# Attention pipeline schedule: the q/k normalising product moves from GpSimd to VectorE, with the front and slot order adjusted and GpSimd's front steps rewritten to match

A Trainium2 kernel in raw Bass, reviewed for correctness before it was run.

## The reference

~~~python
import numpy as np
import jax
import jax.numpy as jnp
def _softmax(x, axis=-1):
    return jax.nn.softmax(x, axis=axis)
def _gelu(x):
    return jax.nn.gelu(x, approximate=True)
def _silu(x):
    return jax.nn.silu(x)
def _sigmoid(x):
    return jax.nn.sigmoid(x)
def _layernorm(x, axis=-1, eps=1e-05):
    m = jnp.mean(x, axis=axis, keepdims=True)
    v = jnp.var(x, axis=axis, keepdims=True)
    return (x - m) / jnp.sqrt(v + eps)
def _scatter_add(tgt, idx, src, axis=0):
    return tgt.at[idx].add(src)
def _segment_sum(src, seg, n):
    return jax.ops.segment_sum(src, seg, n)
kernel_name = 'mk_sandwich_d1_jaxref_r8_da9002'
def setup_inputs(seed: int=0):
    np.random.seed(seed)
    _w = jnp.asarray
    def _L0_attn_setup():
        import jax, jax.numpy as jnp
        import numpy as np
        B, S, D = (2, 256, 256)
        HQK, HV, HD = (16, 32, 128)
        K = 4
        CHUNK = 64
        EPS = 1e-06
        def _rmsnorm(x, eps=EPS):
            return x * jax.lax.rsqrt(jnp.mean(x * x, axis=-1, keepdims=True) + eps)
        def _chunk_gated_delta_rule(q, k, v, g, beta):
            inv = HD ** (-0.5)
            q = _rmsnorm(q) * inv
            k = _rmsnorm(k) * inv
            tr = lambda t: jnp.swapaxes(t, 1, 2).astype(jnp.float32)
            q, k, v = (tr(q), tr(k), tr(v))
            g, beta = (tr(g), tr(beta))
            Bq, H, S0 = (q.shape[0], q.shape[1], q.shape[2])
            pad = -S0 % CHUNK
            if pad:
                pz4 = [(0, 0), (0, 0), (0, pad), (0, 0)]
                q, k, v = (jnp.pad(q, pz4), jnp.pad(k, pz4), jnp.pad(v, pz4))
                pz3 = [(0, 0), (0, 0), (0, pad)]
                g, beta = (jnp.pad(g, pz3), jnp.pad(beta, pz3))
            Sp = S0 + pad
            NC = Sp // CHUNK
            q = q * HD ** (-0.5)
            v_beta = v * beta[..., None]
            k_beta = k * beta[..., None]
            rs = lambda t: t.reshape(Bq, H, NC, CHUNK, -1)
            q, k, v, k_beta, v_beta = (rs(q), rs(k), rs(v), rs(k_beta), rs(v_beta))
            g = jnp.cumsum(g.reshape(Bq, H, NC, CHUNK), axis=-1)
            tril = jnp.tril(jnp.ones((CHUNK, CHUNK), bool))
            stril = jnp.tril(jnp.ones((CHUNK, CHUNK), bool), -1)
            decay = jnp.where(tril, jnp.exp(g[..., :, None] - g[..., None, :]), 0.0)
            M = jnp.where(stril, jnp.einsum('bhncd,bhnmd->bhncm', k_beta, k) * decay, 0.0)
            eye = jnp.eye(CHUNK, dtype=q.dtype)
            T = jax.scipy.linalg.solve_triangular(eye + M, jnp.broadcast_to(eye, M.shape), lower=True)
            v_c = jnp.einsum('bhnij,bhnjd->bhnid', T, v_beta)
            k_cumdecay = jnp.einsum('bhnij,bhnjd->bhnid', T, k_beta * jnp.exp(g)[..., None])
            def step(state, inp):
                q_i, k_i, v_i, g_i, dec_i, kcd_i = inp
                attn = jnp.einsum('bhcd,bhed->bhce', q_i, k_i) * dec_i
                v_new = v_i - jnp.einsum('bhcd,bhde->bhce', kcd_i, state)
                out_i = jnp.einsum('bhcd,bhde->bhce', q_i * jnp.exp(g_i)[..., None], state) + jnp.einsum('bhce,bhed->bhcd', attn, v_new)
                g_last = g_i[..., -1]
                state = state * jnp.exp(g_last)[..., None, None] + jnp.einsum('bhcd,bhce->bhde', k_i * jnp.exp(g_last[..., None] - g_i)[..., None], v_new)
                return (state, out_i)
            mv = lambda t: jnp.moveaxis(t, 2, 0)
            init = jnp.zeros((Bq, H, HD, HD), q.dtype)
            _, out = jax.lax.scan(step, init, (mv(q), mv(k), mv(v_c), mv(g), mv(decay), mv(k_cumdecay)))
            out = jnp.moveaxis(out, 0, 2).reshape(Bq, H, Sp, HD)[:, :, :S0]
            return jnp.swapaxes(out, 1, 2)
        key = jax.random.key(seed)
        ks = jax.random.split(key, 8)
        qkvz_dim = (2 * HQK + 2 * HV) * HD
        ba_dim = 2 * HV
        conv_dim = (2 * HQK + HV) * HD
        f32 = jnp.float32
        return {'x': jax.random.normal(ks[0], (B, S, D), f32), 'W_qkvz': jax.random.normal(ks[1], (qkvz_dim, D), f32) * 0.02, 'W_ba': jax.random.normal(ks[2], (ba_dim, D), f32) * 0.02, 'conv_w': jax.random.normal(ks[3], (conv_dim, K), f32) * 0.3, 'dt_bias': jnp.ones((HV,), f32), 'A_log': jax.random.uniform(ks[4], (HV,), f32, minval=0.0, maxval=2.0), 'norm_w': jnp.ones((HD,), f32), 'W_out': jax.random.normal(ks[5], (D, HV * HD), f32) * 0.02}
    _L0_attn_in = _L0_attn_setup()
    def _L0_ffn_setup():
        import jax, jax.numpy as jnp
        import numpy as np
        D_MODEL = 256
        D_HIDDEN = 176
        NUM_SHARED = 2
        NUM_ROUTED = 32
        TOP_K = 6
        def _expert_apply(xf, w1, b1, w2, b2):
            return jnp.maximum(xf @ w1 + b1, 0.0) @ w2 + b2
        key = jax.random.key(seed)
        ks = jax.random.split(key, 11)
        d, h = (D_MODEL, D_HIDDEN)
        s1 = 1.0 / np.sqrt(d)
        s2 = 1.0 / np.sqrt(h)
        x = jax.random.normal(ks[0], (2, 256, d), dtype=jnp.float32)
        sw1 = jax.random.uniform(ks[1], (NUM_SHARED, d, h), jnp.float32, -s1, s1)
        sb1 = jax.random.uniform(ks[2], (NUM_SHARED, h), jnp.float32, -s1, s1)
        sw2 = jax.random.uniform(ks[3], (NUM_SHARED, h, d), jnp.float32, -s2, s2)
        sb2 = jax.random.uniform(ks[4], (NUM_SHARED, d), jnp.float32, -s2, s2)
        rw1 = jax.random.uniform(ks[5], (NUM_ROUTED, d, h), jnp.float32, -s1, s1)
        rb1 = jax.random.uniform(ks[6], (NUM_ROUTED, h), jnp.float32, -s1, s1)
        rw2 = jax.random.uniform(ks[7], (NUM_ROUTED, h, d), jnp.float32, -s2, s2)
        rb2 = jax.random.uniform(ks[8], (NUM_ROUTED, d), jnp.float32, -s2, s2)
        router_w = jax.random.uniform(ks[9], (d, NUM_ROUTED), jnp.float32, -s1, s1)
        router_b = jax.random.uniform(ks[10], (NUM_ROUTED,), jnp.float32, -s1, s1)
        return {'x': x, 'sw1': sw1, 'sb1': sb1, 'sw2': sw2, 'sb2': sb2, 'rw1': rw1, 'rb1': rb1, 'rw2': rw2, 'rb2': rb2, 'router_w': router_w, 'router_b': router_b}
    _L0_ffn_in = _L0_ffn_setup()
    _d = {'L0_attn_x': _L0_attn_in['x'], 'L0_attn_W_qkvz': _L0_attn_in['W_qkvz'], 'L0_attn_W_ba': _L0_attn_in['W_ba'], 'L0_attn_conv_w': _L0_attn_in['conv_w'], 'L0_attn_dt_bias': _L0_attn_in['dt_bias'], 'L0_attn_A_log': _L0_attn_in['A_log'], 'L0_attn_norm_w': _L0_attn_in['norm_w'], 'L0_attn_W_out': _L0_attn_in['W_out'], 'L0_ffn_sw1': _L0_ffn_in['sw1'], 'L0_ffn_sb1': _L0_ffn_in['sb1'], 'L0_ffn_sw2': _L0_ffn_in['sw2'], 'L0_ffn_sb2': _L0_ffn_in['sb2'], 'L0_ffn_rw1': _L0_ffn_in['rw1'], 'L0_ffn_rb1': _L0_ffn_in['rb1'], 'L0_ffn_rw2': _L0_ffn_in['rw2'], 'L0_ffn_rb2': _L0_ffn_in['rb2'], 'L0_ffn_router_w': _L0_ffn_in['router_w'], 'L0_ffn_router_b': _L0_ffn_in['router_b']}
    _x0 = _d['L0_attn_x']
    _d['L0_attn_x'] = jax.random.normal(jax.random.fold_in(jax.random.key(seed), 1), (4, 256, 256), dtype=_x0.dtype)
    del _x0
    return _d
def reference(L0_attn_x, L0_attn_W_qkvz, L0_attn_W_ba, L0_attn_conv_w, L0_attn_dt_bias, L0_attn_A_log, L0_attn_norm_w, L0_attn_W_out, L0_ffn_sw1, L0_ffn_sb1, L0_ffn_sw2, L0_ffn_sb2, L0_ffn_rw1, L0_ffn_rb1, L0_ffn_rw2, L0_ffn_rb2, L0_ffn_router_w, L0_ffn_router_b):
    def _L0_attn_ref(x, W_qkvz, W_ba, conv_w, dt_bias, A_log, norm_w, W_out):
        import jax, jax.numpy as jnp
        import numpy as np
        B, S, D = (2, 256, 256)
        HQK, HV, HD = (16, 32, 128)
        K = 4
        CHUNK = 64
        EPS = 1e-06
        def _rmsnorm(x, eps=EPS):
            return x * jax.lax.rsqrt(jnp.mean(x * x, axis=-1, keepdims=True) + eps)
        def _chunk_gated_delta_rule(q, k, v, g, beta):
            inv = HD ** (-0.5)
            q = _rmsnorm(q) * inv
            k = _rmsnorm(k) * inv
            tr = lambda t: jnp.swapaxes(t, 1, 2).astype(jnp.float32)
            q, k, v = (tr(q), tr(k), tr(v))
            g, beta = (tr(g), tr(beta))
            Bq, H, S0 = (q.shape[0], q.shape[1], q.shape[2])
            pad = -S0 % CHUNK
            if pad:
                pz4 = [(0, 0), (0, 0), (0, pad), (0, 0)]
                q, k, v = (jnp.pad(q, pz4), jnp.pad(k, pz4), jnp.pad(v, pz4))
                pz3 = [(0, 0), (0, 0), (0, pad)]
                g, beta = (jnp.pad(g, pz3), jnp.pad(beta, pz3))
            Sp = S0 + pad
            NC = Sp // CHUNK
            q = q * HD ** (-0.5)
            v_beta = v * beta[..., None]
            k_beta = k * beta[..., None]
            rs = lambda t: t.reshape(Bq, H, NC, CHUNK, -1)
            q, k, v, k_beta, v_beta = (rs(q), rs(k), rs(v), rs(k_beta), rs(v_beta))
            g = jnp.cumsum(g.reshape(Bq, H, NC, CHUNK), axis=-1)
            tril = jnp.tril(jnp.ones((CHUNK, CHUNK), bool))
            stril = jnp.tril(jnp.ones((CHUNK, CHUNK), bool), -1)
            decay = jnp.where(tril, jnp.exp(g[..., :, None] - g[..., None, :]), 0.0)
            M = jnp.where(stril, jnp.einsum('bhncd,bhnmd->bhncm', k_beta, k) * decay, 0.0)
            eye = jnp.eye(CHUNK, dtype=q.dtype)
            T = jax.scipy.linalg.solve_triangular(eye + M, jnp.broadcast_to(eye, M.shape), lower=True)
            v_c = jnp.einsum('bhnij,bhnjd->bhnid', T, v_beta)
            k_cumdecay = jnp.einsum('bhnij,bhnjd->bhnid', T, k_beta * jnp.exp(g)[..., None])
            def step(state, inp):
                q_i, k_i, v_i, g_i, dec_i, kcd_i = inp
                attn = jnp.einsum('bhcd,bhed->bhce', q_i, k_i) * dec_i
                v_new = v_i - jnp.einsum('bhcd,bhde->bhce', kcd_i, state)
                out_i = jnp.einsum('bhcd,bhde->bhce', q_i * jnp.exp(g_i)[..., None], state) + jnp.einsum('bhce,bhed->bhcd', attn, v_new)
                g_last = g_i[..., -1]
                state = state * jnp.exp(g_last)[..., None, None] + jnp.einsum('bhcd,bhce->bhde', k_i * jnp.exp(g_last[..., None] - g_i)[..., None], v_new)
                return (state, out_i)
            mv = lambda t: jnp.moveaxis(t, 2, 0)
            init = jnp.zeros((Bq, H, HD, HD), q.dtype)
            _, out = jax.lax.scan(step, init, (mv(q), mv(k), mv(v_c), mv(g), mv(decay), mv(k_cumdecay)))
            out = jnp.moveaxis(out, 0, 2).reshape(Bq, H, Sp, HD)[:, :, :S0]
            return jnp.swapaxes(out, 1, 2)
        Bq, Sq, _ = x.shape
        ratio = HV // HQK
        mixed_qkvz = jnp.einsum('bsd,od->bso', x, W_qkvz)
        mixed_ba = jnp.einsum('bsd,od->bso', x, W_ba)
        qkvz = mixed_qkvz.reshape(Bq, Sq, HQK, 2 * HD + 2 * ratio * HD)
        ba = mixed_ba.reshape(Bq, Sq, HQK, 2 * ratio)
        q = qkvz[..., :HD]
        k = qkvz[..., HD:2 * HD]
        v = qkvz[..., 2 * HD:(2 + ratio) * HD].reshape(Bq, Sq, HV, HD)
        z = qkvz[..., (2 + ratio) * HD:].reshape(Bq, Sq, HV, HD)
        b = ba[..., :ratio].reshape(Bq, Sq, HV)
        a = ba[..., ratio:].reshape(Bq, Sq, HV)
        qkv = jnp.concatenate([q.reshape(Bq, Sq, -1), k.reshape(Bq, Sq, -1), v.reshape(Bq, Sq, -1)], axis=-1)
        conv_dim = qkv.shape[-1]
        xc = jnp.swapaxes(qkv, 1, 2)
        yc = jax.lax.conv_general_dilated(xc, conv_w[:, None, :], (1,), [(K - 1, 0)], feature_group_count=conv_dim)
        qkv = jax.nn.silu(jnp.swapaxes(yc, 1, 2))
        d_qk = HQK * HD
        q = qkv[..., :d_qk].reshape(Bq, Sq, HQK, HD)
        k = qkv[..., d_qk:2 * d_qk].reshape(Bq, Sq, HQK, HD)
        v = qkv[..., 2 * d_qk:].reshape(Bq, Sq, HV, HD)
        beta = jax.nn.sigmoid(b)
        g = -jnp.exp(A_log) * jax.nn.softplus(a + dt_bias)
        q = jnp.repeat(q, ratio, axis=2)
        k = jnp.repeat(k, ratio, axis=2)
        core = _chunk_gated_delta_rule(q, k, v, g, beta)
        h = core.astype(jnp.float32)
        h = h * jax.lax.rsqrt(jnp.mean(h * h, axis=-1, keepdims=True) + EPS)
        h = norm_w * h * jax.nn.silu(z.astype(jnp.float32))
        out = jnp.einsum('bsf,df->bsd', h.reshape(Bq, Sq, HV * HD), W_out)
        return out
    def _L0_ffn_ref(x, sw1, sb1, sw2, sb2, rw1, rb1, rw2, rb2, router_w, router_b):
        import jax, jax.numpy as jnp
        import numpy as np
        D_MODEL = 256
        D_HIDDEN = 176
        NUM_SHARED = 2
        NUM_ROUTED = 32
        TOP_K = 6
        def _expert_apply(xf, w1, b1, w2, b2):
            return jnp.maximum(xf @ w1 + b1, 0.0) @ w2 + b2
        B, S, d = x.shape
        flat = x.reshape(-1, d)
        T = flat.shape[0]
        def sh_body(acc, p):
            w1, b1, w2, b2 = p
            return (acc + _expert_apply(flat, w1, b1, w2, b2), None)
        shared_out, _ = jax.lax.scan(sh_body, jnp.zeros_like(flat), (sw1, sb1, sw2, sb2))
        shared_out = shared_out / NUM_SHARED
        logits = flat @ router_w + router_b
        probs = jax.nn.softmax(logits, axis=-1)
        topk_p, topk_i = jax.lax.top_k(probs, TOP_K)
        topk_p = topk_p / jnp.sum(topk_p, axis=-1, keepdims=True)
        gates = jnp.zeros((T, NUM_ROUTED), dtype=flat.dtype)
        gates = gates.at[jnp.arange(T)[:, None], topk_i].add(topk_p)
        def r_body(acc, p):
            w1, b1, w2, b2, g = p
            return (acc + g[:, None] * _expert_apply(flat, w1, b1, w2, b2), None)
        routed_out, _ = jax.lax.scan(r_body, jnp.zeros_like(flat), (rw1, rb1, rw2, rb2, gates.T))
        return (shared_out + routed_out).reshape(B, S, d)
    x = L0_attn_x
    x = x + _layernorm(_L0_attn_ref(_layernorm(x, axis=-1), L0_attn_W_qkvz, L0_attn_W_ba, L0_attn_conv_w, L0_attn_dt_bias, L0_attn_A_log, L0_attn_norm_w, L0_attn_W_out), axis=-1)
    x = x + _layernorm(_L0_ffn_ref(_layernorm(x, axis=-1), L0_ffn_sw1, L0_ffn_sb1, L0_ffn_sw2, L0_ffn_sb2, L0_ffn_rw1, L0_ffn_rb1, L0_ffn_rw2, L0_ffn_rb2, L0_ffn_router_w, L0_ffn_router_b), axis=-1)
    return x
_drawn_inputs = setup_inputs
def setup_inputs(seed=0):
    import zlib
    import numpy as np
    out = dict(_drawn_inputs(seed))
    spreads = {'L0_attn_dt_bias': (1.0, 0.2), 'L0_attn_norm_w': (1.0, 0.2)}
    factors = {'L0_ffn_rb1': 3.221}
    for name, (base, spread) in spreads.items():
        noise = np.random.default_rng([zlib.crc32(name.encode()), seed]).standard_normal(out[name].shape)
        drawn = base * np.exp(spread * noise) if base else spread * noise
        out[name] = jnp.asarray(drawn.astype(out[name].dtype))
    for name, factor in factors.items():
        out[name] = (out[name] * factor).astype(out[name].dtype)
    return out
~~~

## The kernel before

This version passed the check below.

Parts that the change does not touch are left out, as marked.

~~~python
from contextlib import ExitStack
import numpy as np
import concourse.bass as bass
from concourse import mybir
F32 = mybir.dt.float32
F16 = mybir.dt.float16
U8 = mybir.dt.uint8
ALU = mybir.AluOpType
ACT = mybir.ActivationFunctionType
AX = mybir.AxisListType.X
P = 128
B, S, D = 4, 256, 256
TOK = B * S
NT = TOK // P
KT = D // P
HQK, HV, HD = 16, 32, 128
GW = 6 * HD
NLEV = 7
NE, NSH, DH = 34, 2, 176
TOPK = 6
NPAD = 8 - TOPK
MH = DH // 2
EPS_LN, EPS_RMS = 1e-5, 1e-6
SPLIT = 256.0
UNSPLIT = 1.0 / (SPLIT * SPLIT)
SPLIT_H = 64.0
UNSPLIT_O = 1.0 / (SPLIT * SPLIT_H)
PARTS = ((0, 0), (0, 1), (1, 0))
KINDS = (2, 3, 1, 0)
FILLS = 20
GD_ST1, GD_LN1, GD_ABS, GD_G, GD_BETA, GD_SCAL = 16, 24, 26, 29, 31, 33
GD_ST2, GD_ST3, GD_LN2, GD_LMAX, GD_GATES, GD_MOE0, GD_ST4, GD_OUT = 49, 74, 82, 85, 107, 111, 127, 136
GP_BIAS, GP_ZERO = 4, 6
C_G, C_BETA, C_NEG, C_ELB = range(4)
# ... lines 35 to 51 left out
def build(nc, x, wqkvz, wba, convw, dtb, alog, normw, wout, w1, b1, w2, b2, rw, rb, c32, eye16, lev, out):
    ctx = ExitStack()
    with ctx:
        def sb(name, shape, dt=F32):
            return ctx.enter_context(nc.sbuf_tensor(name, shape, dt))
        def sem(name):
            return ctx.enter_context(nc.semaphore(name))
        bank = [ctx.enter_context(nc.psum_tensor(f"bank{i}", [P, 512], F32)) for i in range(8)]
        FB = bank[0:2]
        KQ_BANK, KB_BANK = bank[2], bank[3]
        X_BANK, WT_BANK = bank[4], bank[5]
        Y_BANK, R_BANK = bank[6], bank[7]
# ... lines 64 to 89 left out
        xpad = sb("xpad", [P, 4, B, S + 3])
        sil = sb("sil", [P, 4, TOK])
        xn = sil[:, 0:2].rearrange("p a (t d) -> p (a t) d", d=D)
        sq = sb("sq", [P, 2, TOK])
        rs = sq
        kq = sb("kq", [P, 2, B, 2, S])
        vtok = sb("vtok", [P, 2, NT, 2, HD])
        zs = sb("zs", [P, 2, 2, TOK])
# ... lines 98 to 111 left out
        u32 = sb("u32", [P, 2, 4, P])
        y0 = sb("y0", [P, 2, P])
        rr = sb("rr", [P, 2, P])
        r1 = sb("r1", [P, 2, P])
# ... lines 116 to 129 left out
        rbs = sb("rbs", [P, NE - NSH])
        h32 = sil[0:MH, 2:4].rearrange("p i (h t) -> p (i h) t", h=2)
        hid = kq[0:MH].rearrange("p q b k s -> p (q b k s)").bitcast(F16).rearrange(
            "p (e h m t) -> p e h m t", e=2, h=2, m=2)
        w2hl = [b[0:MH].rearrange("p w m c -> p (w m c)").rearrange("p (h k n) -> p h k n", h=2, k=2)
# ... lines 135 to 149 left out
        s_levm, s_wo, s_wo_odd = sem("s_levm"), sem("s_wo"), sem("s_wo_odd")
        s_apart = {e: sem(f"s_apart{n}") for n, e in enumerate((nc.vector.engine, nc.scalar.engine, nc.gpsimd.engine))}
        s_fill, s_empty, s_conv, s_silu, s_sq, s_rs, s_kq, s_sc, s_wos = map(
            sem, ("s_fill", "s_empty", "s_conv", "s_silu", "s_sq", "s_rs", "s_kq", "s_sc", "s_wos"))
        s_gm, s_kk, s_arg, s_mask, s_cross, s_exp, s_at, s_nt, s_l16, s_a32, s_tu = map(
            sem, ("s_gm", "s_kk", "s_arg", "s_mask", "s_cross", "s_exp", "s_at", "s_nt", "s_l16", "s_a32", "s_tu"))
        s_x, s_xev, s_wm, s_wtm, s_tup, s_uup, s_u32 = map(
            sem, ("s_x", "s_xev", "s_wm", "s_wtm", "s_tup", "s_uup", "s_u32"))
        s_y, s_y0, s_a, s_r, s_vn, s_p, s_r1, s_o, s_hsq, s_hz, s_ss, s_ln2, s_rr, s_ht, s_op, s_acc = map(
            sem, ("s_y", "s_y0", "s_a", "s_r", "s_vn", "s_p", "s_r1", "s_o", "s_hsq", "s_hz", "s_ss", "s_ln2",
                  "s_rr", "s_ht", "s_op", "s_acc"))
        s_mh, s_mr, s_hl, s_mo, s_ma = map(sem, ("s_mh", "s_mr", "s_hl", "s_mo", "s_ma"))
        block = ctx.enter_context(nc.Block())
        def grp(gg, off, per, n):
            v = per * off + n
            return v if gg is None else gg * (2 * per) + v
        def wait_g(eng, s, G, per, n):
            gg, off = G
            if gg is None and per * off + n <= 0:
                return
            eng.wait_ge(s, grp(gg, off, per, n))
        def wait_u(eng, s, U, per, n):
            (gg, off), b = U
            wait_g(eng, s, (gg, off), 4 * per, per * b + n)
        def apart(eng):
            eng.sem_inc(s_apart[eng.engine], 1)
        def before(G, k):
            return (G[0], G[1] - k)
        def wait_e(eng, s, ee, p, per, n):
            v = per * p + n
            if isinstance(ee, int):
                if 2 * per * ee + v > 0:
                    eng.wait_ge(s, 2 * per * ee + v)
            else:
                eng.wait_ge(s, ee * (2 * per) + v)
        def experts(eng, expert):
            expert(0, 0)
            expert(0, 1)
            with eng.Fori(1, NE // 2) as ee:
                expert(ee, 0)
                expert(ee, 1)
        SLOT = [("levw", 0), ("y0", 0), ("out", 0), ("levx", 1), ("front", 0), ("levw", 1), ("y1", 0), ("front", 1),
                ("levx", 2), ("levw", 2), ("y2", 0), ("levx", 3), ("p", 0), ("levw", 3), ("front", 2), ("y0", 1),
                ("levx", 4), ("pre", 0), ("levw", 4), ("y1", 1), ("front", 3), ("levx", 5), ("pre", 1), ("levw", 5),
                ("y2", 1), ("front", 4), ("levx", 6), ("o", 0), ("pre", 2), ("levw", 6), ("front", 5), ("o", 1),
                ("front", 6)]
        FRONT = {
            (0, 0): [("fill", 0)], (0, 1): [("fill", 1)], (0, 2): [("fill", 2), ("tap", 0), ("tap", 1)],
            (0, 4): [("fill", 3), ("tap", 2)], (0, 5): [("fill", 4), ("tap", 3)], (0, 6): [("fill", 5), ("tap", 4)],
            (1, 0): [("tap", 5), ("tap", 6)], (1, 1): [("fill", 6), ("tap", 7)], (1, 2): [("tap", 8)],
            (1, 4): [("fill", 7), ("tap", 9)], (1, 5): [("tap", 10), ("tap", 11)], (1, 6): [("tap", 12), ("tap", 13)],
            (2, 0): [("tap", 14), ("silu", 0), ("fill", 8)], (2, 1): [("tap", 15), ("fill", 9), ("fill", 10)],
            (2, 2): [("silu", 1), ("fill", 11), ("sq", 0)], (2, 3): [("fill", 16)],
            (2, 4): [("fill", 12)], (2, 5): [("fill", 13)], (2, 6): [("norm", 0), ("fill", 14)],
            (3, 0): [("fill", 15), ("split", 0)], (3, 1): [("norm", 1), ("fill", 17)],
            (3, 3): [("fill", 18), ("split", 1)],
            (3, 4): [("fill", 19)],
        }
        FILL_AT = [i for key in sorted(FRONT) for s, i in FRONT[key] if s == "fill"]
        RANK = {n: r for r, n in enumerate(FILL_AT)}
        SOLVE = ("y0", "y1", "y2", "p", "o")
        def unit(G, b):
            return (before(G, -(b // B)), b % B)
        def run(engine_steps, G, front=True, first=False, last=False):
            F = before(G, -1)
            for slot in range(B):
                for what, k in SLOT:
                    if what == "front":
                        if front:
                            for part, n in FRONT.get((slot, k), ()):
                                engine_steps[part](F, n)
                    elif what == "pre":
                        if not (last and slot == B - 1):
                            engine_steps["pre"](unit(G, slot + 1), k)
                    elif what == "out":
                        if not (first and slot < 2):
                            engine_steps["o"](unit(G, slot - 2), 2)
                    elif what in SOLVE:
                        if not (first and slot == 0):
                            engine_steps[what](unit(G, slot - 1), k)
                    else:
                        engine_steps[what](unit(G, slot), k)
        def whole_front(engine_steps, F):
            for k in range(2):
                engine_steps["split"](before(F, 1), k)
            for key in sorted(FRONT):
                for part, n in FRONT[key]:
                    engine_steps[part](F, n)
        def attention(eng, engine_steps):
            whole_front(engine_steps, (None, 0))
            for k in range(3):
# ... lines 241 to 246 left out
            run(engine_steps, (None, HQK - 2))
            run(engine_steps, (None, HQK - 1), front=False, last=True)
            for what, k in SLOT:
                if what == "out":
                    engine_steps["o"](((None, HQK - 1), B - 2), 2)
                elif what in SOLVE:
                    engine_steps[what](((None, HQK - 1), B - 1), k)
            engine_steps["o"](((None, HQK - 1), B - 1), 2)
        def nothing(_, __):
            pass
        def following(F):
            return None if F[0] is None and F[1] == HQK - 1 else before(F, -1)
        def group_index(G):
            return G[1] if G[0] is None else G[0] * 2 + G[1]
        @block.sync
        def _(sp):
            sp.dma_start(xs[:], x.rearrange("(t p) d -> p t d", p=P)).then_inc(s_const, 16)
            sp.dma_start(cst[:], c32).then_inc(s_const, 16)
            sp.dma_start(eye[:], eye16).then_inc(s_const, 16)
            sp.dma_start(sq[:].rearrange("p k t -> p (k t)")[:, 0:10 * P], lev.rearrange("p k i -> p (k i)")).then_inc(s_const, 16)
            sp.dma_start(wba_sb[:], wba.rearrange("(k p) n -> p k n", p=P)).then_inc(s_const, 16)
            sp.dma_start(dtb_sb[:], dtb.partition_broadcast(P)).then_inc(s_const, 16)
            sp.dma_start(alog_sb[:], alog.partition_broadcast(P)).then_inc(s_const, 16)
            sp.dma_start(nw_sb[:], normw).then_inc(s_const, 16)
            def load_group(F):
                q = F[1] % 2
                f = group_index(F)
                s = s_w if q == 0 else s_wload_odd
                wait_g(sp, s_ws, before(F, 1), 2, 2)
                sp.dma_start(wt[:], wqkvz[:, :, bass.ds(f, 1), :].rearrange("p k o n -> p k (o n)")
                             ).then_inc(s, 16)
                wait_g(sp, s_conv, before(F, 2), 16, 16)
                sp.dma_start(cw[:, q], convw[:, bass.ds(f, 1)].rearrange("p o k c -> p (o k) c")).then_inc(s, 16)
                wait_g(sp, s_op, before(F, 2), 4, 4)
                sp.dma_start(wo[:, q], wout[:, bass.ds(f, 1)].rearrange("p o v n -> p (o v) n")
                             ).then_inc(s_wo if q == 0 else s_wo_odd, 16)
# ... lines 283 to 309 left out
        def _(pe):
            pe.wait_ge(s_const, 128)
            def split_product(dst, stationary, moving):
                terms = [(k, h, l) for k in range(2) for h, l in PARTS]
                for n, (k, h, l) in enumerate(terms):
                    mm = nc.tensor.matmul(dst, stationary(h, k), moving(l, k), start=(n == 0),
                                          stop=(n == len(terms) - 1))
                return mm
            def transpose_tokens(first, ready, ready_value):
                for n in range(4):
# ... lines 320 to 338 left out
            pe.wait_ge(s_gd, GD_SCAL)
            def fill(F, n):
                q = F[1] % 2
                r = RANK[n]
# ... lines 343 to 362 left out
            def pre(U, k):
# ... lines 364 to 368 left out
                if k >= 1:
                    return
                wait_g(pe, s_kq, G, 2, 2)
                wait_u(pe, s_exp, (G, b - 1), 2, 2)
                kqf = kq[:, q, b].rearrange("p k s -> p (k s)")
                nc.tensor.matmul(KQ_BANK[:, :], kq[:, q, b, 0, 0:P], kqf, start=True, stop=True).then_inc(s_kk, 1)
                wait_u(pe, s_gm, U, 1, 1)
                nc.tensor.matmul(KB_BANK[:, 0:256], kq[:, q, b, 0, P:S], kq[:, q, b, :, P:S], start=True, stop=True)
                nc.tensor.matmul(KB_BANK[:, 256:512], ones, gm[:, w, :, 1, :], start=True, stop=True
                                 ).then_inc(s_kk, 1)
            def levx(U, n):
                w = U[1] % 2
                L, T = l16[:, w], t16[:, w]
# ... lines 382 to 391 left out
                mm.then_inc(s_x, 1)
            def levw(U, n):
                w = U[1] % 2
                L, Ut, X = l16[:, w], u16[:, w], x16[:, w]
# ... lines 396 to 527 left out
        def _(act):
# ... lines 529 to 554 left out
            nc.scalar.activation(zb[:].rearrange("p t h -> p (t h)"), bank[4][:, 0:256], ACT.Exp).then_inc(s_ga, 1)
            def fill(F, n):
                q = F[1] % 2
                r = RANK[n]
# ... lines 559 to 561 left out
                if n < 8:
                    i = n // 2
                    wait_g(act, s_conv, before(F, 1), 16, 4 * i + 4)
                    ins = nc.scalar.mul(xpad[:, i, 2 * half:2 * half + 2, 3:S + 3],
                                        src[:, :].rearrange("p (b s) -> p b s", b=2), UNSPLIT)
                elif n < 12:
                    wait_g(act, s_hz, before(F, 2), 4, 4)
                    ins = nc.scalar.activation(zs[:, q, (n - 8) // 2, half * 512:(half + 1) * 512], src[:, :],
                                               ACT.Silu, scale=UNSPLIT)
                elif n < 16:
                    i = (n - 12) // 2
                    wait_g(act, s_kq, before(F, 1), 2, i + 1)
                    ins = nc.scalar.activation(rs[:, i, half * 512:(half + 1) * 512], src[:, :], ACT.Ln,
                                               bias=bias[:, 1:2])
                else:
                    wait_g(act, s_r, before(F, 2), 8, 8)
                    t = 2 * (n - 16)
                    ins = nc.scalar.copy(vtok[:, q, t:t + 2], src[:, :].rearrange("p (t v d) -> p t v d", t=2, v=2))
# ... lines 580 to 582 left out
            def split(F, k):
                F = following(F)
                if F is not None and k == 0:
                    wait_weights(act, F)
                    wait_g(act, s_fill, before(F, 1), FILLS, RANK[11] + 1)
                    nc.scalar.mul(whl[:, 0], wt[:], SPLIT).then_inc(s_ws, 1)
            def silu(F, k):
                wait_g(act, s_conv, F, 16, 8 * k + 8)
                nc.scalar.activation(sil[:, 2 * k:2 * k + 2], sil[:, 2 * k:2 * k + 2], ACT.Silu).then_inc(s_silu, 1)
            def norm(F, i):
                wait_g(act, s_empty, F, FILLS, RANK[13 + 2 * i] + 1)
                if i == 0:
                    nc.scalar.activation(rs[:, 0], rs[:, 0], ACT.Exp, scale=-0.5).then_inc(s_rs, 1)
                else:
                    nc.scalar.activation(rs[:, 1], rs[:, 1], ACT.Exp, scale=-0.5, bias=bias[:, 2:3]).then_inc(s_rs, 1)
            def pre(U, k):
                (G, b), w = U, U[1] % 2
# ... lines 600 to 618 left out
                nc.scalar.activation(exb[:, w], KB_BANK[:, 256:512].rearrange("p (v i) -> p v i", v=2), ACT.Exp
                                     ).then_inc(s_exp, 1)
            def levx(U, n):
                w = U[1] % 2
                wait_u(act, s_x, U, 6, n)
# ... lines 624 to 635 left out
            def y0_(U, c):
# ... lines 637 to 640 left out
                else:
                    wait_u(act, s_a, U, 2, 1)
                nc.scalar.copy(y0[:].rearrange("p v d -> p (v d)"), Y_BANK[:, 0:256]).then_inc(s_y0, 1)
            def y2_(U, c):
                (G, b), q = U, U[0][1] % 2
# ... lines 646 to 666 left out
            attention(act, {"fill": fill, "tap": nothing, "split": split, "silu": silu, "sq": nothing, "norm": norm,
                            "pre": pre, "levx": levx, "levw": nothing, "y0": y0_, "y1": nothing, "y2": y2_,
                            "p": nothing, "o": o})
            rsqrt_var(GD_ST2, 3)
            rsqrt_var(GD_ST3, 5)
# ... lines 672 to 697 left out
        def _(dve):
# ... lines 699 to 711 left out
            def normalize(dst, src, ready):
                dve.wait_ge(s_lna, ready)
                settle()
                for t in range(NT):
                    step(nc.vector.tensor_scalar(dst[:, t], src[:, t], mv[:, t, 0:1], rstd[:, t:t + 1],
                                                 ALU.subtract, ALU.mult))
            dve.wait_ge(s_const, 128)
            nc.vector.tensor_copy(levm[:].rearrange("p k i -> p (k i)"),
                                  sq[:].rearrange("p k t -> p (k t)")[:, 0:10 * P]).then_inc(s_levm, 1)
            dve.wait_ge(s_levm, 1)
            def split_small(weights, n, width):
                nc.vector.tensor_scalar(weights, weights, SPLIT, None, ALU.mult).then_inc(s_small, 1)
                dve.wait_ge(s_small, n + 1)
                nc.vector.tensor_copy(small_hl[:, 0, :, 0:width], weights).then_inc(s_small, 1)
# ... lines 726 to 728 left out
            def low_transposed(first):
                for n in range(4):
# ... lines 731 to 733 left out
                    nc.vector.scalar_tensor_tensor(out=xT[:, 1, k, at_tokens], in0=FB[n % 2][:, :], scalar=SPLIT,
                                                   in1=xT[:, 0, k, at_tokens], op0=ALU.mult, op1=ALU.subtract
                                                   ).then_inc(s_tpl, 1)
            statistics(xs, GD_ST1)
# ... lines 738 to 745 left out
            step(nc.vector.scalar_tensor_tensor(out=zb[:], in0=ba[:, :, 1], scalar=UNSPLIT, in1=by_tile,
                                                op0=ALU.mult, op1=ALU.add))
            settle()
            step(nc.vector.scalar_tensor_tensor(out=zc[:], in0=zb[:], scalar=-1.0, in1=zb[:], op0=ALU.mult, op1=ALU.max))
            assert done[0] == GD_ABS
            settle()
# ... lines 752 to 757 left out
            step(nc.vector.scalar_tensor_tensor(out=scal[:, C_G], in0=zb[:].rearrange("p t h -> p h t"), scalar=-1.0,
                                                in1=rate, op0=ALU.mult, op1=ALU.mult))
            assert done[0] == GD_G
            step(nc.vector.tensor_scalar(za[:], za[:], 1.0, None, ALU.add))
# ... lines 762 to 764 left out
            settle()
            dve.wait_ge(s_ga, 6)
            flat = lambda a: a.rearrange("p t h -> p (t h)")
            step(nc.vector.tensor_scalar(flat(scal[:, C_NEG]), flat(za[:]), -1.0, None, ALU.mult))
            step(nc.vector.tensor_tensor(flat(scal[:, C_ELB]), flat(zb[:]), flat(scal[:, C_BETA]), ALU.mult))
            assert done[0] == GD_SCAL
            settle()
            dve.wait_ge(s_gp, GP_ZERO)
            def tap(F, j):
                q, i = F[1] % 2, j // 4
                dst = sil[:, i].rearrange("p (b s) -> p b s", b=B)
                if j % 4:
                    n = j % 4 - 1
                    wait_g(dve, s_conv, F, 16, j)
                    nc.vector.scalar_tensor_tensor(out=dst, in0=xpad[:, i, :, n:S + n], scalar=cw[:, q, i, n:n + 1],
                                                   in1=dst, op0=ALU.mult, op1=ALU.add).then_inc(s_conv, 1)
                    return
                wait_g(dve, s_empty, F, FILLS, RANK[2 * i + 1] + 1)
                if i == 0:
                    wait_weights(dve, F)
                    wait_g(dve, s_fill, before(F, 1), FILLS, FILLS)
                if i == 2:
                    wait_g(dve, s_kq, before(F, 1), 2, 2)
                    wait_g(dve, s_sq, before(F, 1), 2, 2)
                nc.vector.tensor_scalar(dst, xpad[:, i, :, 3:S + 3], cw[:, q, i, 3:4], None, ALU.mult
                                        ).then_inc(s_conv, 1)
            def split(F, k):
                F = following(F)
                if F is not None and k == 1:
                    wait_g(dve, s_ws, F, 2, 1)
                    nc.vector.scalar_tensor_tensor(out=whl[:, 1], in0=wt[:], scalar=SPLIT, in1=whl[:, 0],
                                                   op0=ALU.mult, op1=ALU.subtract).then_inc(s_ws, 1)
            def norm(F, i):
                if i == 0:
                    q, f = F[1] % 2, group_index(F)
                    wait_g(dve, s_vn, before(F, 2), 24, 24)
                    nc.vector.tensor_copy(sc[:, q], scal[:, :, bass.ds(f * 2, 2), :]).then_inc(s_sc, 1)
            def pre(U, k):
                (G, b), w, q = U, U[1] % 2, U[0][1] % 2
                prev2 = (G, b - 2)
                if k >= 1:
                    if k == 1:
                        decayed(U)
                    return
                wait_u(dve, s_kk, U, 2, 1)
                wait_u(dve, s_at, prev2, 2, 1)
                wait_u(dve, s_nt, prev2, 4, 4)
                nc.vector.tensor_tensor(kqm[:, w, 0], KQ_BANK[:, :].rearrange("p (k c i) -> p k c i", k=2, c=2)[:, :, 0],
                                        mask2, ALU.mult).then_inc(s_mask, 1)
                wait_u(dve, s_kk, U, 2, 2)
                nc.vector.tensor_tensor(kqm[:, w, 1], KB_BANK[:, 0:256].rearrange("p (k i) -> p k i", k=2),
                                        mask2, ALU.mult).then_inc(s_mask, 1)
            def decayed(U):
                (G, b), w, q = U, U[1] % 2, U[0][1] % 2
                prev2 = (G, b - 2)
                wait_u(dve, s_exp, U, 2, 2)
                wait_u(dve, s_mask, U, 2, 2)
                wait_u(dve, s_a32, prev2, 1, 1)
                wait_g(dve, s_sc, G, 1, 1)
                for v in range(2):
                    for c in range(2):
                        nc.vector.scalar_tensor_tensor(
                            out=nt[:, w, v, c], in0=kqm[:, w, c, 0], scalar=sc[:, q, C_BETA, v, 2 * b + c:2 * b + c + 1],
                            in1=ex[:, w, v, c], op0=ALU.mult, op1=ALU.mult).then_inc(s_nt, 1)
            def levw(U, n):
                w = U[1] % 2
                T, Ut = t16[:, w], u16[:, w]
                by4 = lambda k: levm[:, k].unsqueeze(1).to_broadcast([P, 4, P])
                quad = lambda a: a.rearrange("p (m c) -> p m c", m=4)
                wait_u(dve, s_wm, U, 6, n + 1) if n < 6 else None
                if n == 0:
# ... lines 836 to 872 left out
            def p(U, _):
# ... lines 874 to 877 left out
                for v in range(2):
                    nc.vector.scalar_tensor_tensor(
                        out=r1[:, v], in0=R_BANK[:, v * P:(v + 1) * P], scalar=sc[:, q, C_NEG, v, 2 * b + 1:2 * b + 2],
                        in1=vtok[:, q, 2 * b + 1, v], op0=ALU.mult, op1=ALU.add).then_inc(s_r1, 1)
            def o(U, k):
                (G, b), q = U, U[0][1] % 2
                if k == 0:
                    wait_u(dve, s_hsq, U, 1, 1)
                    wait_u(dve, s_ht, (G, b - 1), 1, 1)
                    nc.vector.tensor_tensor(hz[:].rearrange("p (v s) -> p v s", v=2),
                                            R_BANK[:, :].rearrange("p (v s) -> p v s", v=2),
                                            zs[:, q, :, b * S:(b + 1) * S], ALU.mult).then_inc(s_hz, 1)
                elif k == 1:
                    wait_u(dve, s_hz, U, 1, 1)
                    wait_u(dve, s_rr, U, 1, 1)
                    wait_u(dve, s_op, (G, b - 1), 1, 1)
                    nc.vector.tensor_tensor(hT[:].rearrange("p v c i -> p (v c i)"), hz[:], hrs[:], ALU.mult
                                            ).then_inc(s_ht, 1)
                else:
                    wait_u(dve, s_op, U, 1, 1)
                    wait_g(dve, s_acc, before(G, 1), 4, b + 1)
                    nc.vector.tensor_tensor(acc[:, 2 * b:2 * b + 2].rearrange("p t d -> p (t d)"),
                                            acc[:, 2 * b:2 * b + 2].rearrange("p t d -> p (t d)"),
                                            R_BANK[:, :], ALU.add).then_inc(s_acc, 1)
            attention(dve, {"fill": nothing, "tap": tap, "split": split, "silu": nothing, "sq": nothing, "norm": norm,
                            "pre": pre, "levx": nothing, "levw": levw, "y0": nothing, "y1": y1_, "y2": nothing,
                            "p": p, "o": o})
            dve.wait_ge(s_acc, 4 * HQK)
# ... lines 906 to 918 left out
            step(nc.vector.scalar_tensor_tensor(
                out=score, in0=bank[2][:, 0:256].rearrange("p (t e) -> p t e", t=NT), scalar=UNSPLIT,
                in1=rbs[:].unsqueeze(1).to_broadcast([P, NT, 32]), op0=ALU.mult, op1=ALU.add))
            settle()
            step(nc.vector.tensor_reduce(red[:], score, AX, ALU.max))
# ... lines 924 to 941 left out
            step(nc.vector.tensor_tensor(gates[:, :, NSH:], gates[:, :, NSH:],
                                         red[:].unsqueeze(2).to_broadcast([P, NT, 32]), ALU.mult))
            step(nc.vector.memset(gates[:, :, 0:NSH], 1.0 / NSH))
            assert done[0] == GD_GATES
# ... lines 946 to 948 left out
            assert done[0] == GD_MOE0
            nc.vector.tensor_scalar(gates_o[:], gates[:], UNSPLIT_O, None, ALU.mult).then_inc(s_small, 1)
            nc.vector.tensor_scalar(b1s[:], b1s[:], SPLIT_H, None, ALU.mult).then_inc(s_small, 1)
            dve.wait_ge(s_small, 8)
            settle()
            def expert(ee, p):
                for half in range(2):
                    for m in range(2):
                        n = 2 * half + m
                        wait_e(dve, s_mr, ee, p, 8, 2 * n + 2)
                        at_tokens = slice(half * 512, (half + 1) * 512)
                        nc.vector.tensor_tensor(hid[:, p, 1, m, at_tokens], h32[:, n], hid[:, p, 0, m, at_tokens],
                                                ALU.subtract).then_inc(s_hl, 1)
                for i in range(4):
                    wait_e(dve, s_mo, ee, p, 4, i + 1)
                    for t in (2 * i, 2 * i + 1):
                        wait_e(dve, s_ma, ee, p, 8, t - 7)
                        nc.vector.scalar_tensor_tensor(
                            out=acc[:, t], in0=bank[4 + i][:, (t % 2) * D:(t % 2 + 1) * D],
                            scalar=gates_o[:, t, bass.ds(ee * 2 + p, 1)], in1=acc[:, t], op0=ALU.mult, op1=ALU.add
                        ).then_inc(s_ma, 1)
            experts(dve, expert)
            dve.wait_ge(s_ma, 8 * NE)
            statistics(acc, GD_ST4)
            normalize(acc, acc, 8)
            settle()
            step(nc.vector.tensor_tensor(acc[:], acc[:], xs[:], ALU.add))
            assert done[0] == GD_OUT
        @block.gpsimd
        def _(pool):
            for n, value in enumerate((EPS_LN, HD * EPS_RMS, -0.5 * float(np.log(HD)), EPS_RMS)):
                nc.gpsimd.memset(bias[:, n:n + 1], value).then_inc(s_gp, 1)
            nc.gpsimd.memset(xpad[:, :, :, 0:3], 0.0).then_inc(s_gp, 1)
            nc.gpsimd.memset(acc[:], 0.0).then_inc(s_gp, 1)
            pool.wait_ge(s_const, 128)
            pool.wait_ge(s_gp, GP_ZERO)
            def norm(F, i):
                q = F[1] % 2
                if i == 0:
                    wait_g(pool, s_kk, before(F, 2), 8, 8)
                wait_g(pool, s_rs, F, 2, i + 1)
                nc.gpsimd.tensor_tensor(kq[:, q, :, i], sil[:, 2 + i].rearrange("p (b s) -> p b s", b=B),
                                        rs[:, i].rearrange("p (b s) -> p b s", b=B), ALU.mult).then_inc(s_kq, 1)
            def scale_wo(F, k):
                if k:
                    return
                q = F[1] % 2
                wait_load(pool, (s_wo, s_wo_odd), F, 16)
                apart(pool)
                nc.gpsimd.tensor_scalar(wo[:, q], wo[:, q], nw_sb[:, 0:1], None, ALU.mult).then_inc(s_wos, 1)
            def square(F, _):
                wait_g(pool, s_silu, F, 2, 2)
                wait_g(pool, s_kq, before(F, 1), 2, 2)
                for i in range(2):
                    nc.gpsimd.tensor_tensor(sq[:, i], sil[:, 2 + i], sil[:, 2 + i], ALU.mult).then_inc(s_sq, 1)
            def pre(U, k):
                (G, b), w, q = U, U[1] % 2, U[0][1] % 2
                prev2 = (G, b - 2)
                if k >= 1:
                    decayed(U, k)
                    return
                wait_g(pool, s_sc, G, 1, 1)
                wait_u(pool, s_arg, prev2, 1, 1)
                for v in range(2):
                    ins = nc.gpsimd.tensor_tensor(
                        gm[:, w, v], upper.unsqueeze(1).to_broadcast([P, 2, P]),
                        sc[:, q, C_G, v, 2 * b:2 * b + 2].unsqueeze(2).to_broadcast([P, 2, P]), ALU.mult)
                ins.then_inc(s_gm, 1)
                wait_u(pool, s_wtm, prev2, 6, 6)
                wait_u(pool, s_u32, prev2, 1, 1)
                apart(pool)
                nc.gpsimd.tensor_copy(t16[:, w], eye[:]).then_inc(s_tu, 1)
                nc.gpsimd.tensor_copy(u16[:, w], eye[:]).then_inc(s_tu, 1)
            def decayed(U, k):
                w, prev2 = U[1] % 2, (U[0], U[1] - 2)
                if k == 2:
                    wait_u(pool, s_nt, U, 4, 4)
                    wait_u(pool, s_a, prev2, 2, 2)
                    nc.gpsimd.tensor_tensor(a32[:, w], nt[:, w].rearrange("p v c i -> p (v c) i"),
                                            ident.unsqueeze(1).to_broadcast([P, 4, P]), ALU.add).then_inc(s_a32, 1)
                    return
                wait_u(pool, s_exp, U, 2, 2)
                wait_u(pool, s_mask, U, 2, 2)
                wait_u(pool, s_cross, U, 1, 1)
                wait_u(pool, s_o, prev2, 1, 1)
                for v in range(2):
                    ins = nc.gpsimd.tensor_tensor(at[:, w, v], kqm[:, w, :, 1], ex[:, w, v], ALU.mult)
                ins.then_inc(s_at, 1)
                nc.gpsimd.tensor_tensor(qx[:, w], cross[:, w, 1:2].to_broadcast([P, 2, P]), exb[:, w], ALU.mult
                                        ).then_inc(s_at, 1)
            def levw(U, n):
                if n == 6:
                    w = U[1] % 2
                    wait_u(pool, s_uup, U, 7, 7)
                    wait_u(pool, s_y, (U[0], U[1] - 2), 4, 4)
                    apart(pool)
                    nc.gpsimd.tensor_copy(u32[:, w], u16[:, w]).then_inc(s_u32, 1)
            attention(pool, {"fill": nothing, "tap": nothing, "split": nothing, "silu": scale_wo, "sq": square, "norm": norm,
                             "pre": pre, "levx": nothing, "levw": levw, "y0": nothing, "y1": nothing, "y2": nothing,
                             "p": nothing, "o": nothing})
            pool.wait_ge(s_acc, 4 * HQK)
            def expert(ee, p):
                pool.wait_ge((s_wload, s_wload2)[p], ee * 32 + 32)
                wait_e(pool, s_mo, ee, p, 4, -4)
                for n, (src, high, low) in enumerate(((w1s[:, p], w1hl[:, p, 0], w1hl[:, p, 1]),
                                                      (w2s[:, p], w2hl[p][:, 0], w2hl[p][:, 1]))):
                    apart(pool)
                    nc.gpsimd.tensor_scalar(src, src, SPLIT, None, ALU.mult).then_inc(s_w1x, 1)
                    wait_e(pool, s_w1x, ee, p, 6, 3 * n + 1)
                    apart(pool)
                    nc.gpsimd.tensor_copy(high, src).then_inc(s_w1x, 1)
                    wait_e(pool, s_w1x, ee, p, 6, 3 * n + 2)
                    nc.gpsimd.tensor_tensor(low, src, high, ALU.subtract).then_inc(s_w1x, 1)
            experts(pool, expert)
def kernel(**inputs):
    import concourse.bacc as bacc
    from concourse.bass_utils import run_bass_kernel_spmd
    a = {k: np.asarray(v) for k, v in inputs.items()}
    at = lambda n: a["L0_attn_" + n]
    ff = lambda n: a["L0_ffn_" + n]
    both = lambda n: np.concatenate([ff("s" + n), ff("r" + n)], axis=0)
    c32, eye16, lev = shape_constants()
    wba = at("W_ba").reshape(HQK, 2, 2, D).transpose(1, 0, 2, 3).reshape(2 * HV, D).T
    cw = at("conv_w")
    cq, ck, cv = (c.reshape(HQK, -1, HD, 4) for c in (cw[:2048], cw[2048:4096], cw[4096:]))
    convw = np.concatenate([cv, ck, cq], axis=1).transpose(2, 0, 1, 3)
    feeds = {
        "x": at("x").reshape(TOK, D),
        "wqkvz": at("W_qkvz").T.reshape(KT, P, HQK, GW).transpose(1, 0, 2, 3),
        "wba": wba,
        "convw": convw,
# ... lines 1080 to 1095 left out
    for name, v in feeds.items():
        v = np.ascontiguousarray(v)
        arrays[name] = v
        args.append(nc.dram_tensor(name, v.shape, mybir.dt.from_np(v.dtype), kind="ExternalInput").ap())
    out = nc.dram_tensor("out", (TOK, D), F32, kind="ExternalOutput").ap()
    build(nc, *args, out)
    r = run_bass_kernel_spmd(nc, [arrays], core_ids=[0])
    return r.results[0]["out"].reshape(B, S, D)
~~~

## The change

The change takes the multiply that forms normalised `kq` off GpSimd, where a two-input elementwise op is slow, and gives it to VectorE next to the `sc` copy. Fills 14 and 15 and the second `norm` step move earlier in the front, so that `kq` of the next group is ready sooner for `pre`. In each slot the output projection `out` is issued ahead of `y0`. GpSimd keeps the `wo` scaling, the squares and its per-unit work.

~~~diff
--- before.py
+++ after.py
@@ -187,9 +187,9 @@
             expert(0, 1)
             with eng.Fori(1, NE // 2) as ee:
                 expert(ee, 0)
                 expert(ee, 1)
-        SLOT = [("levw", 0), ("y0", 0), ("out", 0), ("levx", 1), ("front", 0), ("levw", 1), ("y1", 0), ("front", 1),
+        SLOT = [("levw", 0), ("out", 0), ("y0", 0), ("levx", 1), ("front", 0), ("levw", 1), ("y1", 0), ("front", 1),
                 ("levx", 2), ("levw", 2), ("y2", 0), ("levx", 3), ("p", 0), ("levw", 3), ("front", 2), ("y0", 1),
                 ("levx", 4), ("pre", 0), ("levw", 4), ("y1", 1), ("front", 3), ("levx", 5), ("pre", 1), ("levw", 5),
                 ("y2", 1), ("front", 4), ("levx", 6), ("o", 0), ("pre", 2), ("levw", 6), ("front", 5), ("o", 1),
                 ("front", 6)]
@@ -199,10 +199,10 @@
             (1, 0): [("tap", 5), ("tap", 6)], (1, 1): [("fill", 6), ("tap", 7)], (1, 2): [("tap", 8)],
             (1, 4): [("fill", 7), ("tap", 9)], (1, 5): [("tap", 10), ("tap", 11)], (1, 6): [("tap", 12), ("tap", 13)],
             (2, 0): [("tap", 14), ("silu", 0), ("fill", 8)], (2, 1): [("tap", 15), ("fill", 9), ("fill", 10)],
             (2, 2): [("silu", 1), ("fill", 11), ("sq", 0)], (2, 3): [("fill", 16)],
-            (2, 4): [("fill", 12)], (2, 5): [("fill", 13)], (2, 6): [("norm", 0), ("fill", 14)],
-            (3, 0): [("fill", 15), ("split", 0)], (3, 1): [("norm", 1), ("fill", 17)],
+            (2, 4): [("fill", 12)], (2, 5): [("fill", 13), ("fill", 14)], (2, 6): [("norm", 0), ("fill", 15)],
+            (3, 0): [("norm", 1), ("split", 0)], (3, 1): [("fill", 17)],
             (3, 3): [("fill", 18), ("split", 1)],
             (3, 4): [("fill", 19)],
         }
         FILL_AT = [i for key in sorted(FRONT) for s, i in FRONT[key] if s == "fill"]
@@ -794,12 +794,16 @@
                     wait_g(dve, s_ws, F, 2, 1)
                     nc.vector.scalar_tensor_tensor(out=whl[:, 1], in0=wt[:], scalar=SPLIT, in1=whl[:, 0],
                                                    op0=ALU.mult, op1=ALU.subtract).then_inc(s_ws, 1)
             def norm(F, i):
+                q, f = F[1] % 2, group_index(F)
                 if i == 0:
-                    q, f = F[1] % 2, group_index(F)
                     wait_g(dve, s_vn, before(F, 2), 24, 24)
                     nc.vector.tensor_copy(sc[:, q], scal[:, :, bass.ds(f * 2, 2), :]).then_inc(s_sc, 1)
+                    wait_g(dve, s_kk, before(F, 2), 8, 8)
+                wait_g(dve, s_rs, F, 2, i + 1)
+                nc.vector.tensor_tensor(kq[:, q, :, i], sil[:, 2 + i].rearrange("p (b s) -> p b s", b=B),
+                                        rs[:, i].rearrange("p (b s) -> p b s", b=B), ALU.mult).then_inc(s_kq, 1)
             def pre(U, k):
                 (G, b), w, q = U, U[1] % 2, U[0][1] % 2
                 prev2 = (G, b - 2)
                 if k >= 1:
@@ -981,18 +985,9 @@
             nc.gpsimd.memset(xpad[:, :, :, 0:3], 0.0).then_inc(s_gp, 1)
             nc.gpsimd.memset(acc[:], 0.0).then_inc(s_gp, 1)
             pool.wait_ge(s_const, 128)
             pool.wait_ge(s_gp, GP_ZERO)
-            def norm(F, i):
-                q = F[1] % 2
-                if i == 0:
-                    wait_g(pool, s_kk, before(F, 2), 8, 8)
-                wait_g(pool, s_rs, F, 2, i + 1)
-                nc.gpsimd.tensor_tensor(kq[:, q, :, i], sil[:, 2 + i].rearrange("p (b s) -> p b s", b=B),
-                                        rs[:, i].rearrange("p (b s) -> p b s", b=B), ALU.mult).then_inc(s_kq, 1)
-            def scale_wo(F, k):
-                if k:
-                    return
+            def scale_wo(F, _):
                 q = F[1] % 2
                 wait_load(pool, (s_wo, s_wo_odd), F, 16)
                 apart(pool)
                 nc.gpsimd.tensor_scalar(wo[:, q], wo[:, q], nw_sb[:, 0:1], None, ALU.mult).then_inc(s_wos, 1)
@@ -1042,9 +1037,9 @@
                     wait_u(pool, s_uup, U, 7, 7)
                     wait_u(pool, s_y, (U[0], U[1] - 2), 4, 4)
                     apart(pool)
                     nc.gpsimd.tensor_copy(u32[:, w], u16[:, w]).then_inc(s_u32, 1)
-            attention(pool, {"fill": nothing, "tap": nothing, "split": nothing, "silu": scale_wo, "sq": square, "norm": norm,
+            attention(pool, {"fill": nothing, "tap": nothing, "split": nothing, "silu": scale_wo, "sq": square, "norm": nothing,
                              "pre": pre, "levx": nothing, "levw": levw, "y0": nothing, "y1": nothing, "y2": nothing,
                              "p": nothing, "o": nothing})
             pool.wait_ge(s_acc, 4 * HQK)
             def expert(ee, p):
~~~

## The check

The check is the build for the chip, then a run in the instruction-level simulator with its race detector on. The run must end, and the outputs must be finite and agree with the reference within bounds. The ways it can end:

A. it passes
B. a data race: two accesses to the same memory (SBUF, PSUM or DRAM) that nothing orders, a PSUM bank conflict among them
C. a semaphore race: a wait that different increments can meet, or an increment or clear that is not ordered with a wait and can change what the wait sees
D. deadlock or hang: instructions wait on each other for ever, whether the build finds the cycle, the simulator stops, or the run times out
E. NaN or inf turns up in an output or on the way
F. wrong values: finite, but they differ from the reference by more than the check allows
G. a read of memory that was never written or still holds another tile's data, or an access out of bounds
H. the build refuses the kernel: no space, an operand or instruction that the hardware rules do not allow, or a check of the builder such as low-precision accumulation
I. the chip stops the program with an error

## The review, before the run

**GpSimd front steps (least trusted).** The table still maps `"silu": scale_wo`. `FRONT` still holds two silu entries, `("silu", 0)` at (2, 0) and `("silu", 1)` at (2, 2). Both `run` and `whole_front` call `engine_steps[part](F, n)` for each entry.

The old `scale_wo(F, k)` began with `if k: return`, so it acted once per group. The new `scale_wo(F, _)` has no guard, so it acts twice per group.

Each call runs `nc.gpsimd.tensor_scalar(wo[:, q], wo[:, q], nw_sb[:, 0:1], None, ALU.mult)` in place. Three consequences follow.

- *Ordering.* The second call reads and rewrites `wo[:, q]`, which the first call wrote. Between them Pool executes only `wait_load(pool, (s_wo, s_wo_odd), F, 16)`, which waits on the DMA, and `apart(pool)`, an increment that nothing shown waits on. No Pool wait on `s_wos` separates the two.
  - In `whole_front` the calls are adjacent on Pool. In `run`, Pool has no step between front 0 and front 2 of slot 2, because its `levw` acts only at n = 6 and `pre` comes later.
  - The kernel orders Pool's same-engine dependences by semaphore everywhere else. Pool waits on `s_w1x` between scaling and copying a weight, and on its own `s_u32` before it overwrites `u16`. `apart` appears beside the `s_w1x` wait, so it does not replace one.
  - The Trainium skill's GPSIMD page says that consecutive Pool instructions are not a barrier and that completion gates only what waits on the semaphore. Each Q7 core does keep its own partitions in order, so silicon may tolerate this pair. A detector that wants a semaphore would not.
- *Values.* `wo` ends up scaled by norm_w². `norm_w` is exp(0.2·noise), so each feature's weight is off by about 20 %. The following layernorm does not cancel a per-feature error, so the output would be wrong even if the order held.
- *Counts.* `s_wos` now rises by 2 per group. If PE's hidden wait still assumes one per group, group 1 is met by group 0's second increment. PE is probably still ordered behind the second scaling through `s_sq`, which Pool raises later in its queue.

The second scaling is first issued in `whole_front` for group 0, so an ordering report would precede any output comparison.

**`kq` on VectorE.** The write waits `s_kk` for group F-2 and `s_rs` for 2F+i+1. `s_rs` comes from ACT after its silu on `sil[:, 2:4]`, so both inputs are ready. The PE reads of the F-2 `kq` precede results that DVE has already waited for by slot 2 of F-1. `s_kq` still gets two increments per group, so the waits in PE `pre`, ACT fills 12 to 15, tap 8 and `square` keep their numbers. Safe.

**`sq`/`rs` alias.** `square` for F+1 waits `s_kq` of F, which DVE raises after reading `rs`. ACT fill 14 writes `rs[:, 1]` only, while norm 0 uses `rs[:, 0]`. Safe.

**Fill order.** The tail is 16, 12, 13, 14, 15, 17, 18, 19 before and after. `RANK`, the FB bank choice and the `s_empty` and `s_fill` targets do not change.

**Deadlock.** PE, ACT, DVE and Pool walk the same linear step list. In a norm step DVE waits for ACT, and ACT waits only for its own earlier fills 13 or 15. Norm 1 at (3, 0) precedes `pre` 0 of slot 3. No cycle found.

**`out` before `y0`.** `out` of unit slot-2 needs `s_ht`, raised in the previous slot. `s_ht` follows the `s_hz` and `s_rr` waits, so both earlier `R_BANK` readers have finished. `y0` uses `Y_BANK`. The tail loop over `SLOT` handles either order.

**Build rules.** The new DVE op takes two SBUF fp32 inputs from the same start partition and writes SBUF. Legal.

Chances: A 2 %, B 68 %, C 3 %, D 2 %, E 1 %, F 22 %, G 1 %, H 1 %, I 0 %.

Forecast: B

## The result

The version failed with a data race.

~~~text
RaceCondition: Single-core race (core 0)
READ(wo) without proper synchronization with prior op WRITE(wo) which is Pool instruction #12, but this READ is only synchronized with Pool instructions through #10.
Prior Instruction I-10617 :  PL TensorScalarPtr out=[dt.float32@wo_set:[[1024, 128], [1, 512]]] in=[dt.float32@wo_set:[[1024, 128], [1, 512]], dt.float32@nw_sb_set:[[1, 128], [1, 1]]] op0=AluOpType.mult reverse0=False op1=AluOpType.bypass reverse1=False apply_transpose=False is_tensor_scalar_addr=False is_scalar_tensor_tensor=False is_tensor_tensor_scan=False negate_second_output=False  update:S[s_wos]++1
Current Instruction I-10620 :  PL TensorScalarPtr out=[dt.float32@wo_set:[[1024, 128], [1, 512]]] in=[dt.float32@wo_set:[[1024, 128], [1, 512]], dt.float32@nw_sb_set:[[1, 128], [1, 1]]] op0=AluOpType.mult reverse0=False op1=AluOpType.bypass reverse1=False apply_transpose=False is_tensor_scalar_addr=False is_scalar_tensor_tensor=False is_tensor_tensor_scan=False negate_second_output=False  update:S[s_wos]++1
~~~

## The repair

A later version passed the same check. Against the failing version:

~~~diff
--- before.py
+++ after.py
@@ -980,19 +980,21 @@
             assert done[0] == GD_OUT
         @block.gpsimd
         def _(pool):
             for n, value in enumerate((EPS_LN, HD * EPS_RMS, -0.5 * float(np.log(HD)), EPS_RMS)):
                 nc.gpsimd.memset(bias[:, n:n + 1], value).then_inc(s_gp, 1)
             nc.gpsimd.memset(xpad[:, :, :, 0:3], 0.0).then_inc(s_gp, 1)
             nc.gpsimd.memset(acc[:], 0.0).then_inc(s_gp, 1)
             pool.wait_ge(s_const, 128)
             pool.wait_ge(s_gp, GP_ZERO)
-            def scale_wo(F, _):
+            def scale_wo(F, k):
+                if k:
+                    return
                 q = F[1] % 2
                 wait_load(pool, (s_wo, s_wo_odd), F, 16)
                 apart(pool)
                 nc.gpsimd.tensor_scalar(wo[:, q], wo[:, q], nw_sb[:, 0:1], None, ALU.mult).then_inc(s_wos, 1)
             def square(F, _):
                 wait_g(pool, s_silu, F, 2, 2)
                 wait_g(pool, s_kq, before(F, 1), 2, 2)
                 for i in range(2):
                     nc.gpsimd.tensor_tensor(sq[:, i], sil[:, 2 + i], sil[:, 2 + i], ALU.mult).then_inc(s_sq, 1)
~~~

## Why

The fault is the missing guard in Pool's `scale_wo`. GpSimd's step table still has `"silu": scale_wo`, and `FRONT` still lists two silu steps, `("silu", 0)` at (2, 0) and `("silu", 1)` at (2, 2). Both `run` and `whole_front` call `engine_steps[part](F, n)` for each entry, so `scale_wo` is called twice per group. In the version before, `if k: return` made the second call do nothing. The change replaced the signature by `def scale_wo(F, _)` and dropped those lines, so both calls now act.

Each call runs `nc.gpsimd.tensor_scalar(wo[:, q], wo[:, q], nw_sb[:, 0:1], None, ALU.mult)` in place. Both calls of a group have the same `F`, hence the same `q` and the same half of `wo`.

The events on Pool for one group are these:

1. The first call waits for the load, increments `s_apart`, then multiplies `wo[:, q]` by `nw_sb` and raises `s_wos`.
2. The second call waits for the same load, which is already in, and increments `s_apart`. No shown line waits on `s_apart`.
3. The second multiply reads `wo[:, q]`. Pool has not waited on `s_wos`, so nothing says that the first multiply has finished writing.

The message states this. The prior WRITE(wo) and the current READ(wo) are both `PL TensorScalarPtr` instructions with the same operands, `wo_set` and `nw_sb_set`, and both carry `update:S[s_wos]++1`. Pool's READ is synchronised through instruction #10, while the write is #12. The operand is 512 of 1024 elements per partition, which fits one of the two `q` halves.

Which group's call the tool reports is not settled. An ordinal as low as #12, with six memsets ahead of it, fits group 0 in `whole_front`, where the two calls follow each other on Pool.

The repair puts back `def scale_wo(F, k)` with `if k: return` and changes nothing else. The second multiply no longer exists, so Pool has no second read of `wo[:, q]` in that group to order, and `s_wos` rises once per group again.

This is a cure, because the algorithm wants a single scaling by `norm_w`. A Pool wait on `s_wos` before the second multiply would probably quiet this report, but it would leave each row of `wo` scaled by the square. `norm_w` is drawn as exp(0.2·noise), so at one standard deviation the factor would be about 1.49 instead of 1.22. It acts on each channel inside the output projection, so the layernorm that follows would not cancel it. Neither that variant nor its values were run.

The rest of the change is unaffected by the repair and stays in the version that passed: the `kq` product on VectorE, the moved fills 14 and 15, `norm` 1 at (3, 0), `out` ahead of `y0`, and `"norm": nothing` on Pool. None of these caused the failure.

The evidence does not settle how PE waits on `s_wos`, since those lines are left out. It therefore does not show whether PE could also have read `wo` too early.

## On a chip

The code says yes through the values: where the second multiply reads what the first wrote, `wo` ends up scaled by `norm_w` squared, a wrong result although the order held (not run on a chip). The reported ordering itself may do no harm there, because the Trainium skill's GPSIMD page has each core serving its own 16 partitions in turn and describes stale reads only of partitions that a different core wrote, and both multiplies cover the same partitions. The page does not say that such a pair needs no wait.

## The review in hindsight

The review was right in both cause and letter. The deciding step was to hold the new `scale_wo(F, _)` against its caller: "`FRONT` still holds two silu entries", so a function that lost its `if k: return` acts twice per group.

It then asked what Pool itself waits for between the two calls and found only the load wait and `apart(pool)`. It took the kernel's own habit, the `s_w1x` wait next to `apart`, as a sign that `apart` does not replace a wait. That separated B from F, since the squared scaling alone would have pointed to wrong values.

It also put the ordering report ahead of any output comparison, because the pair first occurs in `whole_front`. Its clearances of the VectorE `kq` product, the fill order and the slot order are consistent with the repaired version, which keeps all three and passes. No real flaw shows.

## What to carry to other kernels

When a step function loses an argument or an early return, count how often the schedule table calls it and check that every call is still meant to act. An in-place update that runs twice can be two faults at once: a value applied twice and a same-engine read after write that needs its own wait. Do not count a semaphore increment as ordering unless some line waits on it. Prefer removing the extra call to adding a wait, which would only order a wrong computation.
